# A change to a kernel

A Trainium2 kernel in raw Bass. Each change is traced through the code before it is run; then its result is given, and at the end why.

## The inputs

From the reference program:

~~~python
kernel_name = 'mk_decoder_preln_d1_seqx_r8_0c2698'
~~~

The reference program's inputs, by name, type and shape:

~~~text
x: float32 [4, 512, 128]
ctx_1024: float32 [4, 154, 128]
L0_attn_W_in: float32 [128, 512]
L0_attn_conv_w: float32 [256, 4]
L0_attn_conv_b: float32 [256]
L0_attn_W_xproj: float32 [256, 96]
L0_attn_W_dt: float32 [64, 256]
L0_attn_b_dt: float32 [256]
L0_attn_A_log: float32 [256, 16]
L0_attn_Dp: float32 [256]
L0_attn_W_out: float32 [256, 128]
L0_xattn_Wq1: float32 [16, 128, 8]
L0_xattn_bq1: float32 [16, 8]
L0_xattn_Wk1: float32 [16, 128, 8]
L0_xattn_bk1: float32 [16, 8]
L0_xattn_Wv1: float32 [16, 128, 8]
L0_xattn_bv1: float32 [16, 8]
L0_xattn_Wo1: float32 [128, 128]
L0_xattn_bo1: float32 [128]
L0_xattn_Wq2: float32 [16, 128, 8]
L0_xattn_bq2: float32 [16, 8]
L0_xattn_Wk2: float32 [16, 128, 8]
L0_xattn_bk2: float32 [16, 8]
L0_xattn_Wv2: float32 [16, 128, 8]
L0_xattn_bv2: float32 [16, 8]
L0_xattn_Wo2: float32 [128, 128]
L0_xattn_bo2: float32 [128]
L0_ffn_Wr: float32 [128, 8]
L0_ffn_br: float32 [8]
L0_ffn_W1: float32 [8, 128, 512]
L0_ffn_b1: float32 [8, 512]
L0_ffn_W2: float32 [8, 512, 128]
L0_ffn_b2: float32 [8, 128]
~~~

## The kernel

This version passes the check below. Parts that the changes do not touch are left out, as marked.

~~~python
from contextlib import ExitStack
import concourse.bass as bass
from concourse import mybir
FP32 = mybir.dt.float32
BF16 = mybir.dt.bfloat16
ALU = mybir.AluOpType
ACT = mybir.ActivationFunctionType
AX = mybir.AxisListType
P = 128
B, L, D = 4, 512, 128
T = L // P
DI, DT = 256, 2
RING = 3
N = 16
RANK = 64
CONV = 4
H, HD = 16, 8
SK, SKP = 154, 160
TAIL = SKP - P
PARTS = 3
PROD = PARTS * PARTS * HD
AUG = 96
KAUG = AUG + PARTS
GH = 4
E, FF = 8, 512
FC = FF // P
FIRST, REST = 9, 51
POOL_ONCE, DVE_ONCE = 33, 8
M_STAT, M_XN, M_CONV, M_BC, M_DT, M_YZ = 9, 13, 21, 26, 29, 33
A_STAT, A_XN, A_V1, A_NM, A_V2 = 9, 13, 17, (21, 34), 30
A_OUT = 39
F_STAT, F_XN, F_LOGITS, F_WT, F_ACC = 9, 13, 16, 23, 24
QK_BANK = (6, 5)
SCALE = float(HD) ** -0.5
NEG = -3.0e38
EPS = 1e-5
SNAP = 16
H1_RING = FC + 2
PT_HEADS = 6
CAUSAL = sum((L - P * j) for j in range(T))
PT_AT = [0, 512, 1024, 896]
PT_UNITS = [(0, 512, [0]), (512, 512, [1, 3]), (1024, 256, [2])]
class Batch:
    def __init__(self, turn, lead):
        self.turn, self.lead = turn, lead
        self.index = turn + lead
        self.first = isinstance(turn, int) and turn + lead == 0
class Signal:
    def __init__(self, nc, ctx, name, per_batch):
        self.name, self.per_batch = name, per_batch
        self.sem = ctx.enter_context(nc.semaphore(name))
        self.seen = 0
        self.here = 0
    def start(self):
        self.here = 0
    def at(self, b, k):
        return b.turn * self.per_batch + (b.lead * self.per_batch + k)
    def by(self, instruction, amount=1):
        instruction.then_inc(self.sem, amount)
        self.seen += amount
        self.here += amount
    def settle(self, engine, b, but=0):
        engine.wait_ge(self.sem, self.at(b, self.here - but))
def merge(*chains):
    placed = []
    for lead, chain in chains:
        total, at = sum(w for *_, w in chain), 0.0
        for name, k, w in chain:
            placed.append(((at + w / 2) / total, lead, name, k))
            at += w
    return [(lead, name, k) for _, lead, name, k in sorted(placed, key=lambda step: step[0])]
def decoder_kernel(nc, x, ctx_tokens, W_in, conv_w, conv_b, W_xproj, W_dt, b_dt, A_log, Dp, W_out,
                   Wq1, bq1, Wk1, bk1, Wv1, bv1, Wo1, bo1, Wq2, bq2, Wk2, bk2, Wv2, bv2, Wo2, bo2,
                   Wr, br, W1, b1, W2, b2, q_scratch, k_scratch, out):
    ctx = ExitStack()
    with ctx:
        def sb(name, shape, dt=FP32):
            return ctx.enter_context(nc.sbuf_tensor(name, shape, dt))
        signals = []
        def sig(name, per_batch):
            signals.append(Signal(nc, ctx, name, per_batch))
            return signals[-1]
        def once(name):
            return ctx.enter_context(nc.semaphore(name))
        w_in = sb("w_in", [P, 2 * DI])
        w_xp = sb("w_xp", [P, DT, AUG])
        w_bc = sb("w_bc", [P, DT, PARTS, 2 * N])
        w_dt = sb("w_dt", [AUG, DI])
        w_out = sb("w_out", [P, DT, D])
        cw = sb("cw", [P, DT, CONV])
        cb = sb("cb", [P, DT])
        bdt = sb("bdt", [P, DT])
        a_neg = sb("a_neg", [P, DT, N])
        a_log = sb("a_log", [P, DT, N])
        dp = sb("dp", [P, DT])
        wq, wk, wv, wo = ([sb(f"w{c}{i}", [P, D]) for i in (1, 2)] for c in "qkvo")
        bq, bk, bocol = ([sb(f"b{c}{i}", [P, 1]) for i in (1, 2)] for c in ("q", "k", "oc"))
        bvrow = [sb(f"bv{i}r", [P, D]) for i in (1, 2)]
        bo2row = sb("bo2r", [P, D])
        wr = sb("wr", [P, E])
        brrow = sb("brr", [P, E])
        w1 = sb("w1", [P, E, FF])
        w2 = sb("w2", [P, E, FC, D])
        b1c = sb("b1c", [P, E, FC])
        b2r = sb("b2r", [E, D])
        ident = sb("ident", [P, P])
        identb = sb("identb", [P, P], BF16)
        mask_q = sb("mask_q", [P, P], BF16)
        mask_k = sb("mask_k", [P, P], BF16)
        select = sb("select", [AUG, 2 * N], BF16)
        eps = sb("eps", [P, 1])
        prefer = sb("prefer", [P, E])
        x_tok = sb("x_tok", [P, T, D])
        mst = sb("mst", [P, T, 6])
        mmv = sb("mmv", [P, T, 2])
        mrs = sb("mrs", [P, T])
        xin = sb("xin", [P, DT, CONV - 1 + L])
        conv = sb("conv", [P, DT, L])
        sz = sb("sz", [P, DT, L])
        mxn = sz[:, 0, :].rearrange("p (t d) -> p t d", t=T)
        xc = sb("xc", [P, DT, L])
        bcs = sb("bcs", [AUG, L], BF16)
        bcm = sb("bcm", [AUG, L], BF16)
        spa = conv
        dts = sb("dts", [P, DT, L])
        u = sb("u", [P, DT, L])
        mxnT = u[:, 0, :]
        dA = sb("dA", [P, 2, DT, L])
        st = sb("st", [P, RING, DT, L])
        xdbl = st[0:AUG, RING - 1, 0, :]
        bcr = st[0:AUG, RING - 1, 1, :]
        ysum = yz = conv
        x1 = sb("x1", [P, T, D])
        ast = sb("ast", [P, T, 6])
        amv = sb("amv", [P, T, 2])
        ars = sb("ars", [P, T])
        axn = sb("axn", [P, T, D])
        axnT = sb("axnT", [P, L])
        ctok = sb("ctok", [P, 2, D])
        ctxT = sb("ctxT", [P, P])
        ctx4 = sb("ctx4", [P, GH, TAIL])
        ot = sb("ot", [P, GH, L])
        qp = ot[:, 0:3, :].bitcast(BF16).rearrange("p a (b t) -> p (a b) t", t=L).rearrange("p (i j) t -> p i j t", i=2)
        q_stack = sb("q_stack", [P, H, L], BF16)
        k_stack = sb("k_stack", [P, H, L], BF16)
        k2_stack = sb("k2_stack", [P, H, SKP], BF16)
        v1a = sb("v1a", [P, T, H, 32])
        v2a = sb("v2a", [P, H, 32])
        v2b = sb("v2b", [P, H, 32])
        negm = sb("negm", [P, T, H])
        nmr = sb("nmr", [P, T, H])
        nmp = sb("nmp", [P, T, PARTS, H], BF16)
        nmT = sb("nmT", [PARTS * H, L], BF16)
        pt = sb("pt", [P, PT_HEADS * CAUSAL])
        pth = pt[:, :].rearrange("p (s c) -> p s c", s=PT_HEADS)
        qf = pt[:, 0:2 * L].rearrange("p (i t) -> p i t", i=2)
        qr = pt[:, 2 * L:4 * L].rearrange("p (i t) -> p i t", i=2)
        orc = sb("orc", [P, T, H])
        otok = axn
        oT = axn[:, :, :].rearrange("p t d -> p (t d)")
        hT = axnT
        x2 = x1
        lg = sb("lg", [P, T, E])
        lmx = sb("lmx", [P, T])
        lex = sb("lex", [P, T, E])
        lsm = sb("lsm", [P, T])
        gate = sb("gate", [P, T])
        oneh = sb("oneh", [P, T, E])
        wte = sb("wte", [P, T, E])
        acc = sb("acc", [P, T, D])
        fst = sb("fst", [P, T, 6])
        fmv = sb("fmv", [P, T, 2])
        frs = sb("frs", [P, T])
        h1 = sb("h1", [P, H1_RING, L])
        fxn = h1[:, H1_RING - 1, :].rearrange("p (t d) -> p t d", t=T)
        fxnT = sb("fxnT", [P, L])
        wteT = h1[0:E, H1_RING - 1, :]
        def cross(g, n):
            at = ((GH + 1) * (g % 2) + n) * L
            return pt[:, at:at + L]
        ps = ctx.enter_context(nc.psum_tensor("ps", [P, 8, 512], FP32))
        loaded = once("loaded")
        loaded_rest = once("loaded_rest")
        pool_once = once("pool_once")
        dve_once = once("dve_once")
        act_once = once("act_once")
        turned = once("turned")
        SELF_MAX = []
        for i in range(T):
            per_bank = L // (P * (i + 1))
            SELF_MAX += [(i, h0, per_bank) for h0 in range(0, H, per_bank)]
        CROSS_MAX = [(i, h0, min(3, H - h0)) for i in range(T) for h0 in range(0, H, 3)]
        x_in = sig("x_in", 16)
        m_dve = sig("m_dve", M_YZ)
        m_rstd = sig("m_rstd", 2)
        m_xnt_ps = sig("m_xnt_ps", 1)
        m_xnt = sig("m_xnt", 1)
        m_xz = sig("m_xz", 4)
        m_xin = sig("m_xin", 2)
        m_silu = sig("m_silu", 2)
        m_xp_ps = sig("m_xp_ps", 2)
        m_xdbl = sig("m_xdbl", 1)
        m_dt_ps = sig("m_dt_ps", 2)
        m_soft = sig("m_soft", 4)
        b_bc = sig("b_bc", N)
        c_bc = sig("c_bc", N)
        decay = sig("decay", N)
        driven = sig("driven", N)
        scanned = sig("scanned", 2 * N)
        weighed = sig("weighed", N)
        summed = sig("summed", N)
        m_out_ps = sig("m_out_ps", 1)
        m_x1 = sig("m_x1", 1)
        ctx_in = sig("ctx_in", 32)
        a_dve = sig("a_dve", A_OUT)
        f_dve = sig("f_dve", F_ACC)
        a_x2 = sig("a_x2", 1)
        a_rstd = sig("a_rstd", 2)
        a_xnt_ps = sig("a_xnt_ps", 1)
        a_xnt = sig("a_xnt", 1)
        qk_ps = sig("qk_ps", 4)
        v_ps = sig("v_ps", 2)
        qk_act = sig("qk_act", 12)
        qk_parts = sig("qk_parts", 8)
        spilled = sig("spilled", 64)
        stacked = sig("stacked", 256)
        s_max_ps = sig("s_max_ps", len(SELF_MAX) + len(CROSS_MAX))
        s_max = sig("s_max", len(SELF_MAX) + len(CROSS_MAX))
        nm_ps = sig("nm_ps", 2)
        nm_sb = sig("nm_sb", 2)
        nm_in = sig("nm_in", 96)
        sc_ps = sig("sc_ps", 3 * H + 5 * H // GH)
        probs = sig("probs", 3 * H + 5 * H // GH)
        pv_ps = sig("pv_ps", 2 * H // GH)
        pv_sb = sig("pv_sb", 2 * H // GH)
        ot_ps = sig("ot_ps", 2 * T)
        o_tok = sig("o_tok", 2 * T)
        oT_ps = sig("oT_ps", 2)
        oT_sb = sig("oT_sb", 2)
        hT_ps = sig("hT_ps", 1)
        hT_sb = sig("hT_sb", 1)
        ct_ps = sig("ct_ps", 1)
        ct_sb = sig("ct_sb", 2)
        o2_ps = sig("o2_ps", 1)
        f_rstd = sig("f_rstd", 2)
        f_xnt_ps = sig("f_xnt_ps", 1)
        f_xnt = sig("f_xnt", 1)
        lg_ps = sig("lg_ps", 1)
        lg_exp = sig("lg_exp", 1)
        wt_ps = sig("wt_ps", 1)
        wt_sb = sig("wt_sb", 1)
        b2_ps = sig("b2_ps", 1)
        h1_ps = sig("h1_ps", E * FC)
        h1_act = sig("h1_act", E * FC)
        ye_ps = sig("ye_ps", E)
        ye_acc = sig("ye_acc", E)
        acc_free = sig("acc_free", 16)
        MAMBA = [("m_norm", 0, 5), ("m_norm2", 0, 4), ("m_in", 0, 5), ("m_conv", 0, 7), ("m_proj", 0, 8), ("m_soft", 0, 8)]
        for n in range(N):
            MAMBA += [("scan", n, 2)] + [("drive", n + 1, 2)] * (n + 1 < N) + [("weigh", n, 2)]
        MAMBA += [("m_out", 0, 4), ("m_out2", 0, 4)]
        ATTEND = [("a_norm", 0, 4), ("a_norm2", 0, 3), ("qkv", 0, 6), ("stack", 0, 12)]
        ATTEND += [("smax", g, 0.8) for g in range(len(SELF_MAX))] + [("negm", 0, 8)]
        ATTEND += [("exp", r, 0.8) for r in range(3 * H)] + [("pv", H // GH - 1, 4)]
        ATTEND += [("o_norm", 0, 4), ("q2", 0, 6), ("stack", 1, 12)]
        ATTEND += [("cmax", g, 0.8) for g in range(len(CROSS_MAX))] + [("negm", 1, 8)]
        ATTEND += [("cexp", r, 1) for r in range((GH + 1) * H // GH)] + [("cpv", H // GH - 1, 3)]
        ATTEND += [("o_norm", 1, 5), ("o_out", 0, 3)]
        FEED = [("f_norm", 0, 1), ("f_norm2", 0, 3), ("f_logits", 0, 3), ("up", 0, 2), ("f_logits2", 0, 3), ("up", 1, 2),
                ("f_route", 0, 4), ("up", 2, 2), ("f_bias", 0, 3), ("up", 3, 2)]
        for e in range(1, E + 1):
            for f in range(FC):
                FEED += [("up", FC * e + f, 1.5)] * (e < E)
                if f < 2:
                    FEED += [("down", T * (e - 1) + 2 * f, 1.5), ("down", T * (e - 1) + 2 * f + 1, 1.5)]
        FEED += [("store", 0, 1)]
        STEPS = merge((2, MAMBA), (1, ATTEND), (0, FEED))
        def walk(engine, steps, ahead=None):
            def turn(t, leads, copy=None):
                mine = [step for step in STEPS if step[0] in leads and step[1] in steps]
                for n, (lead, name, k) in enumerate(mine):
                    if n % SNAP == 0 and not isinstance(t, int) and not ahead:
                        engine.reg_mov(copy, t)
                        t = engine.snap(copy)
                    steps[name](Batch(t, lead), k)
            turn(-2, (2,))
            turn(-1, (2, 1))
            with engine.register("turn") as copy, engine.Fori(0, B - 2) as t:
                if ahead:
                    ahead(t)
                turn(t, (2, 1, 0), copy)
            turn(B - 2, (1, 0))
            turn(B - 1, (0,))
        ctx.enter_context(nc.allow_non_contiguous_dma(reason="biases go to partitions once"))
        block = ctx.enter_context(nc.Block())
        @block.sync
        def _(sp):
            first = [
                (w_in[:, :], W_in), (w_xp[:, :, :], W_xproj.rearrange("(d p) e -> p d e", p=P)),
                (w_dt[0:RANK, :], W_dt), (w_out[:, :, :], W_out.rearrange("(d p) e -> p d e", p=P)),
                (cw[:, :, :], conv_w.rearrange("(d p) k -> p d k", p=P)),
                (cb[:, :], conv_b.rearrange("(d p) -> p d", p=P)),
                (bdt[:, :], b_dt.rearrange("(d p) -> p d", p=P)),
                (a_log[:, :, :], A_log.rearrange("(d p) n -> p d n", p=P)),
                (dp[:, :], Dp.rearrange("(d p) -> p d", p=P)),
            ]
            rest = []
            for i, (q, k, v, o) in enumerate([(Wq1, Wk1, Wv1, Wo1), (Wq2, Wk2, Wv2, Wo2)]):
                for to, w in ((acc[:, 2 * i, :], q), (acc[:, 2 * i + 1, :], k), (wv[i][:, :], v)):
                    rest.append((to.rearrange("d (h e) -> d h e", h=H), w.rearrange("h d e -> d h e")))
                rest.append((wo[i][:, :], o))
            for i, (q, k, v, o) in enumerate([(bq1, bk1, bv1, bo1), (bq2, bk2, bv2, bo2)]):
                for e in range(HD):
                    rest.append((bq[i][e * H:(e + 1) * H, :], q[:, e:e + 1]))
                    rest.append((bk[i][e * H:(e + 1) * H, :], k[:, e:e + 1]))
                rest.append((bvrow[i][:, :], v.rearrange("h e -> (h e)").partition_broadcast(P)))
                rest.append((bocol[i][:, :], o.rearrange("(e o) -> e o", o=1)))
            rest += [
                (bo2row[:, :], bo2.partition_broadcast(P)), (wr[:, :], Wr), (brrow[:, :], br.partition_broadcast(P)),
                (w1[:, :, :], W1.rearrange("e h f -> h e f")),
                (w2[:, :, :, :], W2.rearrange("e (c p) h -> p e c h", p=P)),
                (b1c[:, :, :], b1.rearrange("e (c p) -> p e c", p=P)), (b2r[:, :], b2),
            ]
            assert len(first) == FIRST and len(rest) == REST
            def m_norm(b, _):
                if not b.first:
                    sp.wait_ge(a_dve.sem, a_dve.at(b, T + 1 - a_dve.per_batch))
                x_in.by(sp.dma_start(x_tok[:, :, :], x[b.index].rearrange("(t p) d -> p t d", p=P)), 16)
                if b.first:
                    for to, src in rest:
                        sp.dma_start(to, src).then_inc(loaded_rest, 16)
            def a_norm(b, _):
                sp.wait_ge(ct_ps.sem, ct_ps.at(b, 0))
                ctx_in.by(sp.dma_start(ctok[:, 0, :], ctx_tokens[b.index, 0:P, :]), 16)
                ctx_in.by(sp.dma_start(ctok[0:SK - P, 1, :], ctx_tokens[b.index, P:SK, :]), 16)
            def stack(b, a):
                width, ks = ((L, k_stack), (SK, k2_stack))[a]
                q_of = q_scratch.rearrange("j (e h) t -> (j e) h t", h=H)
                k_of = k_scratch.rearrange("j (e h) t -> (j e) h t", h=H)[:, :, 0:width]
                sp.wait_ge(qk_parts.sem, qk_parts.at(b, 4 * a + 3))
                spilled.by(sp.dma_start(q_scratch.rearrange("j r t -> r j t"), qp[:, 0, :, :]), 16)
                sp.wait_ge(qk_parts.sem, qk_parts.at(b, 4 * a + 4))
                spilled.by(sp.dma_start(k_scratch[:, :, 0:width].rearrange("j r t -> r j t"), qp[:, 1, :, 0:width]), 16)
                sp.wait_ge(sc_ps.sem, sc_ps.at(b, 3 * H * a))
                sp.wait_ge(spilled.sem, spilled.at(b, 32 * a + 32))
                rows = PARTS * HD
                for rep in range(PARTS):
                    at, turn, cut = rep * rows, rep * HD, (PARTS - rep) * HD
                    stacked.by(sp.dma_start(q_stack[at:at + rows, :, :], q_of), 16)
                    stacked.by(sp.dma_start(ks[at:at + cut, :, 0:width], k_of[turn:rows]), 16)
                    if rep:
                        stacked.by(sp.dma_start(ks[at + cut:at + rows, :, 0:width], k_of[0:turn]), 16)
                sp.wait_ge(stacked.sem, stacked.at(b, 128 * (a + 1)))
            def negm_rows(b, a):
                sp.wait_ge(nm_sb.sem, nm_sb.at(b, a + 1))
                for j in range(PARTS):
                    nm_in.by(sp.dma_start(q_stack[AUG + j:AUG + j + 1, :, :], nmT[j * H:(j + 1) * H, :]), 16)
            def store(b, _):
                sp.wait_ge(ye_acc.sem, ye_acc.at(b, E))
                acc_free.by(sp.dma_start(out[b.index].rearrange("(t p) d -> p t d", p=P), acc[:, :, :]), 16)
            def ahead(t):
                m, a, f = Batch(t, 2), Batch(t, 1), Batch(t, 0)
                values = [x[m.index].offset, out[f.index].offset, ctx_tokens[a.index, 0:P, :].offset, ctx_tokens[a.index, P:SK, :].offset]
                values = [v * 4 for v in values]
                values += [a_dve.at(m, T + 1 - a_dve.per_batch), ct_ps.at(a, 0), ye_acc.at(f, E)]
                for i in range(2):
                    values += [qk_parts.at(a, 4 * i + 3), qk_parts.at(a, 4 * i + 4), sc_ps.at(a, 3 * H * i), spilled.at(a, 32 * i + 32),
                               stacked.at(a, 128 * (i + 1)), nm_sb.at(a, i + 1)]
                for v in values:
                    sp.lower_val(v)
            for to, src in first:
                sp.dma_start(to, src).then_inc(loaded, 16)
            walk(sp, {"m_norm": m_norm, "a_norm": a_norm, "stack": stack, "negm": negm_rows, "store": store}, ahead)
            sp.wait_ge(acc_free.sem, acc_free.at(Batch(B, 0), 16))
        @block.gpsimd
        def _(pool):
            pool.memset(ident[:, :], 0.0).then_inc(pool_once, 1)
            pool.memset(mask_q[:, :], 0.0).then_inc(pool_once, 1)
            pool.memset(mask_k[:, :], 0.0).then_inc(pool_once, 1)
            pool.memset(select[:, :], 0.0).then_inc(pool_once, 1)
            pool.wait_ge(pool_once, 4)
            pool.affine_select(out=ident[:, :], in_=ident[:, :], compare_op=ALU.not_equal, fill=1.0,
                               base=0, pattern=[[-1, P]], channel_multiplier=1).then_inc(pool_once, 1)
            pool.affine_select(out=mask_q[:, :], in_=mask_q[:, :], compare_op=ALU.is_ge, fill=NEG,
                               base=0, pattern=[[-1, P]], channel_multiplier=1).then_inc(pool_once, 1)
            pool.affine_select(out=mask_k[:, :], in_=mask_k[:, :], compare_op=ALU.is_ge, fill=NEG,
                               base=0, pattern=[[1, P]], channel_multiplier=-1).then_inc(pool_once, 1)
            for j in range(PARTS):
                pool.affine_select(out=select[:, :], in_=select[:, :], compare_op=ALU.not_equal, fill=1.0,
                                   base=-2 * N * j, pattern=[[-1, 2 * N]], channel_multiplier=1).then_inc(pool_once, 1)
                pool.wait_ge(pool_once, 8 + j)
            for e in range(E):
                pool.memset(prefer[:, e:e + 1], float(E - e)).then_inc(pool_once, 1)
            for view in (v1a, v2a, v2b, q_stack, k_stack, k2_stack):
                pool.memset(view[(slice(None),) * len(view.shape)], 0.0).then_inc(pool_once, 1)
            pool.memset(ctx4[:, :, :], 0.0).then_inc(pool_once, 1)
            pool.wait_ge(pool_once, 25)
            ones = [v1a[:, :, :, HD:HD + 1], v2a[:, :, HD:HD + 1]]
            ones += [v2b[32 * c:32 * c + SK - P, :, :].rearrange("p (g c) x -> p g c x", c=GH)[:, :, c, HD:HD + 1] for c in range(GH)]
            ones += [k_stack[AUG:P, :, :], k2_stack[AUG:P, :, 0:SK]]
            for n, view in enumerate(ones):
                pool.memset(view, 1.0).then_inc(pool_once, 1)
                pool.wait_ge(pool_once, 26 + n)
            pool.wait_ge(loaded_rest, REST * 16)
            for i, to in enumerate((wq[0], wk[0], wq[1], wk[1])):
                if i == 3:
                    pool.wait_ge(turned, 3)
                copy = pool.tensor_copy(to[:, :].rearrange("d (e h) -> d h e", h=H),
                                        acc[:, i, :].rearrange("d (h e) -> d h e", h=H))
                copy.then_inc(*((turned, 1) if i < 3 else (acc_free.sem, 16)))
            def split(b, a):
                width = (L, SK)[a]
                for i, w in ((0, L), (1, width)):
                    pool.wait_ge(qk_act.sem, qk_act.at(b, 6 * a + 2 * i + 2))
                    pool.wait_ge(qk_parts.sem, qk_parts.at(b, 4 * a))
                    qk_parts.by(pool.tensor_tensor(qr[:, i, 0:w], qf[:, i, 0:w], qp[:, i, 0, 0:w], ALU.subtract))
                for i, w in ((0, L), (1, width)):
                    pool.wait_ge(qk_act.sem, qk_act.at(b, 6 * a + 5 + i))
                    qk_parts.by(pool.tensor_tensor(qp[:, i, 2, 0:w], qr[:, i, 0:w], qp[:, i, 1, 0:w], ALU.subtract))
            def add_state(b, n):
                if n == 0:
                    summed.start()
                else:
                    pool.wait_ge(weighed.sem, weighed.at(b, n + 1))
                    summed.settle(pool, b)
                    summed.by(pool.tensor_tensor(ysum[:, :, :], st[:, 0, :, :] if n == 1 else ysum[:, :, :],
                                                 st[:, n % RING, :, :], ALU.add), 2 if n == 1 else 1)
            walk(pool, {"weigh": add_state, "qkv": lambda b, _: split(b, 0), "q2": lambda b, _: split(b, 1)})
        @block.scalar
        def _(act):
            act.wait_ge(loaded, FIRST * 16)
            nc.scalar.activation(a_neg[:, :, :], a_log[:, :, :], ACT.Exp).then_inc(act_once, 1)
            nc.scalar.preload_act_table_set("natural_log_exp_and_others")
            act.wait_ge(dve_once, DVE_ONCE)
            act.wait_ge(pool_once, POOL_ONCE)
            def rstd(b, sig, mv, rs, have, at):
                act.wait_ge(have.sem, have.at(b, at))
                sig.by(nc.scalar.activation(rs[:, :], mv[:, :, 1], ACT.Ln, bias=eps[:, 0:1]))
                act.wait_ge(sig.sem, sig.at(b, 1))
                sig.by(nc.scalar.activation(rs[:, :], rs[:, :], ACT.Exp, scale=-0.5))
            def m_norm(b, _):
                rstd(b, m_rstd, mmv, mrs, m_dve, M_STAT)
            def m_in(b, _):
                act.wait_ge(m_xnt_ps.sem, m_xnt_ps.at(b, 1))
                m_xnt.by(nc.scalar.copy(mxnT[:, :], ps[:, 2, :]))
                for d in range(DT):
                    act.wait_ge(m_xz.sem, m_xz.at(b, d + 1))
                    m_xin.by(nc.scalar.copy(xin[:, d, CONV - 1:], ps[:, 2 + d, :]))
            def m_conv(b, _):
                act.wait_ge(m_xz.sem, m_xz.at(b, 4))
                act.wait_ge(m_dve.sem, m_dve.at(b, 0))
                m_silu.by(nc.scalar.activation(sz[:, :, :], ps[:, 2:4, :], ACT.Silu))
                act.wait_ge(m_dve.sem, m_dve.at(b, M_CONV))
                m_silu.by(nc.scalar.activation(xc[:, :, :], conv[:, :, :], ACT.Silu))
                nc.scalar.preload_act_table_set("natural_log_exp_and_others")
            def m_proj(b, _):
                act.wait_ge(m_xp_ps.sem, m_xp_ps.at(b, 1))
                m_xdbl.by(nc.scalar.copy(xdbl[:, :], ps[0:AUG, 2, :]))
            def m_softplus(b, _):
                for d in range(DT):
                    act.wait_ge(m_dt_ps.sem, m_dt_ps.at(b, d + 1))
                    m_soft.by(nc.scalar.activation(spa[:, d, :], ps[:, 2 + d, :], ACT.Abs, bias=bdt[:, d:d + 1]))
                act.wait_ge(m_soft.sem, m_soft.at(b, 2))
                m_soft.by(nc.scalar.activation(spa[:, :, :], spa[:, :, :], ACT.Exp, scale=-1.0))
                act.wait_ge(m_soft.sem, m_soft.at(b, 3))
                m_soft.by(nc.scalar.activation(spa[:, :, :], spa[:, :, :], ACT.Ln, bias=1.0))
            def scan(b, n):
                if n == 0:
                    act.wait_ge(m_dve.sem, m_dve.at(b, M_DT))
                act.wait_ge(scanned.sem, scanned.at(b, max(DT * (n - 1), 0)))
                for d in range(DT):
                    last = nc.scalar.activation(dA[:, n % 2, d, 1:], dts[:, d, 1:], ACT.Exp, scale=a_neg[:, d, n:n + 1])
                decay.by(last)
            def a_norm(b, _):
                rstd(b, a_rstd, amv, ars, a_dve, A_STAT)
            def qkv(b, _):
                act.wait_ge(a_xnt_ps.sem, a_xnt_ps.at(b, 1))
                a_xnt.by(nc.scalar.copy(axnT[:, :], ps[:, 4, :]))
                act.wait_ge(ct_ps.sem, ct_ps.at(b, 1))
                ct_sb.by(nc.scalar.copy(ctxT[:, :], ps[:, 5, 0:P]))
                ct_sb.by(nc.scalar.copy(ctx4[:, :, 0:SK - P], ps[:, 5, P:SK].unsqueeze(1).to_broadcast([P, GH, SK - P])))
                split(b, 0)
            def split(b, a):
                width = (L, SK)[a]
                if a == 0:
                    act.wait_ge(loaded_rest, REST * 16)
                for i, (w, bias) in enumerate(((L, bq[a]), (width, bk[a]))):
                    act.wait_ge(qk_ps.sem, qk_ps.at(b, 2 * a + i + 1))
                    act.wait_ge(qk_parts.sem, qk_parts.at(b, 4 * a))
                    qk_act.by(nc.scalar.activation(qf[:, i, 0:w], ps[:, QK_BANK[i], 0:w], ACT.Identity, bias=bias[:, 0:1]))
                    act.wait_ge(spilled.sem, spilled.at(b, 32 * a))
                    qk_act.by(nc.scalar.activation(qp[:, i, 0, 0:w], ps[:, QK_BANK[i], 0:w], ACT.Identity, bias=bias[:, 0:1]))
                for i, w in enumerate((L, width)):
                    act.wait_ge(qk_parts.sem, qk_parts.at(b, 4 * a + i + 1))
                    qk_act.by(nc.scalar.copy(qp[:, i, 1, 0:w], qr[:, i, 0:w]))
            def negm_rows(b, a):
                act.wait_ge(nm_ps.sem, nm_ps.at(b, a + 1))
                act.wait_ge(nm_in.sem, nm_in.at(b, 48 * a))
                nm_sb.by(nc.scalar.copy(nmT[:, :], ps[0:PARTS * H, 4, :]))
            def exp(b, r):
                h, (at, w, _) = r // 3, PT_UNITS[r % 3]
                act.wait_ge(pv_ps.sem, pv_ps.at(b, (h - PT_HEADS) // GH + 1 if h >= PT_HEADS else 0))
                act.wait_ge(sc_ps.sem, sc_ps.at(b, r + 1))
                probs.by(nc.scalar.activation(pth[:, h % PT_HEADS, at:at + w], ps[:, 4 + r % 2, 0:w], ACT.Exp, scale=SCALE))
            def cexp(b, m):
                g, r = m // (GH + 1), 3 * H + m
                act.wait_ge(pv_ps.sem, pv_ps.at(b, H // GH + g - 1))
                act.wait_ge(sc_ps.sem, sc_ps.at(b, r + 1))
                probs.by(nc.scalar.activation(cross(g, m % (GH + 1)), ps[:, 4 + r % 2, :], ACT.Exp, scale=SCALE))
            def o_norm(b, a):
                act.wait_ge(oT_ps.sem, oT_ps.at(b, a + 1))
                oT_sb.by(nc.scalar.copy(oT[:, :], ps[:, 4, :]))
            def q2(b, _):
                act.wait_ge(hT_ps.sem, hT_ps.at(b, 1))
                hT_sb.by(nc.scalar.activation(hT[:, :], ps[:, 5, :], ACT.Identity, bias=bocol[0][:, 0:1]))
                split(b, 1)
            def f_norm(b, _):
                rstd(b, f_rstd, fmv, frs, f_dve, F_STAT)
            def f_logits(b, _):
                act.wait_ge(f_xnt_ps.sem, f_xnt_ps.at(b, 1))
                f_xnt.by(nc.scalar.copy(fxnT[:, :], ps[:, 7, :]))
            def f_logits2(b, _):
                act.wait_ge(f_dve.sem, f_dve.at(b, F_LOGITS))
                lg_exp.by(nc.scalar.activation(lex[:, :, :], lg[:, :, :], ACT.Exp))
            def f_route(b, _):
                act.wait_ge(wt_ps.sem, wt_ps.at(b, 1))
                wt_sb.by(nc.scalar.copy(wteT[:, :], ps[0:E, 7, :]))
            def up(b, c):
                if c >= H1_RING:
                    act.wait_ge(ye_ps.sem, ye_ps.at(b, (c - H1_RING) // FC + 1))
                act.wait_ge(h1_ps.sem, h1_ps.at(b, c + 1))
                h1_act.by(nc.scalar.activation(h1[:, c % H1_RING, :], ps[:, c % 2, :], ACT.Relu,
                                               bias=b1c[:, c // FC, c % FC:c % FC + 1]))
            walk(act, {"m_norm": m_norm, "m_in": m_in, "m_conv": m_conv, "m_proj": m_proj, "m_soft": m_softplus, "scan": scan,
                  "a_norm": a_norm, "qkv": qkv, "negm": negm_rows, "exp": exp, "o_norm": o_norm,
                  "q2": q2, "cexp": cexp, "f_norm": f_norm, "f_logits": f_logits, "f_logits2": f_logits2, "f_route": f_route,
                  "up": up})
        @block.vector
        def _(dve):
# ... lines 540 to 550 left out
            def norm_stats(b, sig, src, st, mv, between):
                for t in range(T):
                    sig.by(nc.vector.bn_stats(st[:, t, :], src[:, t, :]))
                sig.settle(dve, b)
                sig.by(between())
                for t in range(T):
                    sig.by(nc.vector.bn_aggr(mv[:, t, :], st[:, t, :]))
                sig.settle(dve, b)
            def norm_scale(b, sig, have, src, mv, rs, to):
                dve.wait_ge(have.sem, have.at(b, 2))
                for t in range(T):
                    sig.by(nc.vector.tensor_scalar(to[:, t, :], src[:, t, :], mv[:, t, 0:1], rs[:, t:t + 1],
                                                   ALU.subtract, ALU.mult))
            def m_norm(b, _):
                m_dve.start()
                dve.wait_ge(x_in.sem, x_in.at(b, 16))
                norm_stats(b, m_dve, x_tok, mst, mmv,
                           lambda: nc.vector.memset(xin[:, :, 0:CONV - 1], 0.0))
            def m_norm2(b, _):
                norm_scale(b, m_dve, m_rstd, x_tok, mmv, mrs, mxn)
# ... lines 571 to 606 left out
            def drive(b, n):
                dve.wait_ge(b_bc.sem, b_bc.at(b, n + 1))
                dve.wait_ge(summed.sem, summed.at(b, max(n - RING + 1, 0)))
                driven.by(nc.vector.tensor_tensor(st[:, n % RING, :, :], u[:, :, :],
                                                  ps[:, 2, :].unsqueeze(1).to_broadcast([P, DT, L]), ALU.mult))
            def scan(b, n):
                dve.wait_ge(decay.sem, decay.at(b, n + 1))
                dve.wait_ge(driven.sem, driven.at(b, n + 1))
                for d in range(DT):
                    scanned.by(nc.vector.tensor_tensor_scan(st[:, n % RING, d, :], dA[:, n % 2, d, :], st[:, n % RING, d, :],
                                                            0.0, ALU.mult, ALU.add))
            def weigh(b, n):
                dve.wait_ge(c_bc.sem, c_bc.at(b, n + 1))
                dve.wait_ge(scanned.sem, scanned.at(b, DT * (n + 1)))
                weighed.by(nc.vector.tensor_tensor(st[:, n % RING, :, :], st[:, n % RING, :, :],
                                                   ps[:, 3, :].unsqueeze(1).to_broadcast([P, DT, L]), ALU.mult))
            def m_out(b, _):
                dve.wait_ge(summed.sem, summed.at(b, N))
                for d in range(DT):
                    m_dve.by(nc.vector.scalar_tensor_tensor(out=yz[:, d, :], in0=xc[:, d, :], scalar=dp[:, d:d + 1],
                                                            in1=ysum[:, d, :], op0=ALU.mult, op1=ALU.add))
                dve.wait_ge(m_silu.sem, m_silu.at(b, 1))
                m_dve.settle(dve, b)
                m_dve.by(nc.vector.tensor_tensor(yz[:, :, :], yz[:, :, :], sz[:, :, :], ALU.mult))
                assert m_dve.here == M_YZ
            def m_out2(b, _):
                dve.wait_ge(m_out_ps.sem, m_out_ps.at(b, 1))
                m_x1.by(nc.vector.tensor_tensor(x_tok[:, :, :], x_tok[:, :, :], ps[:, 2, :].rearrange("p (t d) -> p t d", t=T), ALU.add))
            def a_norm(b, _):
                a_dve.start()
                dve.wait_ge(m_x1.sem, m_x1.at(b, 1))
                if not b.first:
                    dve.wait_ge(f_dve.sem, f_dve.at(b, T + 1 - f_dve.per_batch))
                norm_stats(b, a_dve, x_tok, ast, amv, lambda: nc.vector.tensor_copy(x1[:, :, :], x_tok[:, :, :]))
                assert a_dve.here == A_STAT
            def a_norm2(b, _):
                norm_scale(b, a_dve, a_rstd, x1, amv, ars, axn)
                assert a_dve.here == A_XN
            def qkv(b, _):
                dve.wait_ge(loaded_rest, REST * 16)
                dve.wait_ge(v_ps.sem, v_ps.at(b, 1))
                dve.wait_ge(pv_ps.sem, pv_ps.at(b, 0))
                for t in range(T):
                    a_dve.by(nc.vector.tensor_tensor(v1a[:, t, :, 0:HD], ps[:, 4, t * P:(t + 1) * P].rearrange("p (h e) -> p h e", h=H),
                                                     bvrow[0][:, :].rearrange("p (h e) -> p h e", h=H), ALU.add))
                assert a_dve.here == A_V1
            def smax(b, g):
                i, h0, n = SELF_MAX[g]
                dve.wait_ge(s_max_ps.sem, s_max_ps.at(b, g + 1))
                s_max.by(nc.vector.tensor_reduce(negm[:, i, h0:h0 + n],
                                                 ps[:, 4 + g % 3, :].rearrange("p (c k) -> p c k", k=P * (i + 1))
                                                 if n * P * (i + 1) == L else ps[:, 4 + g % 3, 0:P * (i + 1)].unsqueeze(1),
                                                 AX.X, ALU.max, negate=True))
            def cmax(b, g):
                i, h0, n = CROSS_MAX[g]
                dve.wait_ge(s_max_ps.sem, s_max_ps.at(b, len(SELF_MAX) + g + 1))
                s_max.by(nc.vector.tensor_reduce(negm[:, i, h0:h0 + n],
                                                 ps[:, 4 + g % 3, 0:n * SK].rearrange("p (c k) -> p c k", k=SK),
                                                 AX.X, ALU.max, negate=True))
            def negm_rows(b, a):
                dve.wait_ge(s_max.sem, s_max.at(b, (len(SELF_MAX), len(SELF_MAX) + len(CROSS_MAX))[a]))
                a_dve.by(nc.vector.tensor_copy(nmp[:, :, 0, :], negm[:, :, :]))
                a_dve.settle(dve, b)
                a_dve.by(nc.vector.tensor_tensor(nmr[:, :, :], negm[:, :, :], nmp[:, :, 0, :], ALU.subtract))
                a_dve.settle(dve, b)
                a_dve.by(nc.vector.tensor_copy(nmp[:, :, 1, :], nmr[:, :, :]))
                a_dve.settle(dve, b)
                a_dve.by(nc.vector.tensor_tensor(nmp[:, :, 2, :], nmr[:, :, :], nmp[:, :, 1, :], ALU.subtract))
                a_dve.settle(dve, b)
                assert a_dve.here == A_NM[a]
            def take_pv(b, a, g):
                n = a * (H // GH) + g
                dve.wait_ge(pv_ps.sem, pv_ps.at(b, n + 1))
                dve.wait_ge(ot_ps.sem, ot_ps.at(b, T * a))
                pv_sb.by(nc.vector.tensor_copy(ot[:, g, :], ps[:, 6, :]))
            def exp(b, r):
                if r >= 3 * GH and r % (3 * GH) == 6:
                    take_pv(b, 0, r // (3 * GH) - 1)
            def cexp(b, m):
                if m > GH and m % (GH + 1) == 3:
                    take_pv(b, 1, m // (GH + 1) - 1)
            def o_norm(b, a):
                for i in range(T):
                    dve.wait_ge(ot_ps.sem, ot_ps.at(b, T * a + i + 1))
                    o = ps[:, 4 + i % 3, :].rearrange("p (h x) -> p h x", x=32)
                    a_dve.by(nc.vector.reciprocal(orc[:, i, :].unsqueeze(2), o[:, :, HD:HD + 1]))
                    a_dve.settle(dve, b)
                    o_tok.by(nc.vector.tensor_tensor(otok[:, i, :].rearrange("p (h e) -> p h e", h=H), o[:, :, 0:HD],
                                                     orc[:, i, :].unsqueeze(2).to_broadcast([P, H, HD]), ALU.mult))
            def o_out(b, _):
                dve.wait_ge(o2_ps.sem, o2_ps.at(b, 1))
                a_dve.by(nc.vector.tensor_tensor(x1[:, :, :], x1[:, :, :], ps[:, 5, :].rearrange("p (t d) -> p t d", t=T), ALU.add))
                a_dve.settle(dve, b)
                a_x2.by(nc.vector.tensor_tensor(x1[:, :, :], x1[:, :, :], bo2row[:, :].unsqueeze(1).to_broadcast([P, T, D]), ALU.add))
                assert a_dve.here == A_OUT
            def q2(b, _):
                dve.wait_ge(v_ps.sem, v_ps.at(b, 2))
                a_dve.by(nc.vector.tensor_tensor(v2a[:, :, 0:HD], ps[:, 4, 0:P].rearrange("p (h e) -> p h e", h=H),
# ... lines 705 to 713 left out
            def f_norm(b, _):
                f_dve.start()
                dve.wait_ge(a_x2.sem, a_x2.at(b, 1))
                dve.wait_ge(acc_free.sem, acc_free.at(b, 16))
                norm_stats(b, f_dve, x1, fst, fmv, lambda: nc.vector.tensor_copy(acc[:, :, :], x1[:, :, :]))
                assert f_dve.here == F_STAT
            def f_norm2(b, _):
                norm_scale(b, f_dve, f_rstd, acc, fmv, frs, fxn)
                assert f_dve.here == F_XN
            def route(b, part):
                chain = lambda ins: (f_dve.by(ins), f_dve.settle(dve, b))
                wide = lambda col: col[:, :].unsqueeze(2).to_broadcast([P, T, E])
                row = lambda r: r[:, :].unsqueeze(1).to_broadcast([P, T, E])
                if part == 0:
                    dve.wait_ge(lg_ps.sem, lg_ps.at(b, 1))
                    chain(nc.vector.tensor_tensor(lg[:, :, :], ps[:, 7, 0:T * E].rearrange("p (t e) -> p t e", t=T), row(brrow), ALU.add))
                    chain(nc.vector.tensor_reduce(lmx[:, :], lg[:, :, :], AX.X, ALU.max))
                    chain(nc.vector.tensor_tensor(lg[:, :, :], lg[:, :, :], wide(lmx), ALU.subtract))
                    assert f_dve.here == F_LOGITS
                elif part == 1:
                    chain(nc.vector.tensor_scalar(oneh[:, :, :], lg[:, :, :], 0.0, None, ALU.is_equal))
                    chain(nc.vector.tensor_tensor(oneh[:, :, :], oneh[:, :, :], row(prefer), ALU.mult))
                    chain(nc.vector.tensor_reduce(lmx[:, :], oneh[:, :, :], AX.X, ALU.max))
                    chain(nc.vector.tensor_tensor(oneh[:, :, :], oneh[:, :, :], wide(lmx), ALU.is_equal))
                    dve.wait_ge(lg_exp.sem, lg_exp.at(b, 1))
                    chain(nc.vector.tensor_reduce(lsm[:, :], lex[:, :, :], AX.X, ALU.add))
                    chain(nc.vector.reciprocal(gate[:, :], lsm[:, :]))
                    chain(nc.vector.tensor_tensor(wte[:, :, :], oneh[:, :, :], wide(gate), ALU.mult))
                    assert f_dve.here == F_WT
                else:
                    dve.wait_ge(b2_ps.sem, b2_ps.at(b, 1))
                    chain(nc.vector.tensor_tensor(acc[:, :, :], acc[:, :, :], ps[:, 7, :].rearrange("p (t d) -> p t d", t=T), ALU.add))
                    assert f_dve.here == F_ACC
            def add_expert(b, n):
                if n % T < T - 1:
                    return
                e = n // T
                dve.wait_ge(ye_ps.sem, ye_ps.at(b, e + 1))
# ... lines 752 to 758 left out
            walk(dve, {"m_norm": m_norm, "m_norm2": m_norm2, "m_conv": m_conv, "m_proj": m_proj, "m_soft": m_softplus, "scan": scan,
                  "drive": drive, "weigh": weigh, "m_out": m_out, "m_out2": m_out2,
                  "a_norm": a_norm, "a_norm2": a_norm2, "qkv": qkv, "smax": smax, "negm": negm_rows, "exp": exp,
                  "pv": lambda b, g: take_pv(b, 0, g), "o_norm": o_norm, "q2": q2, "cmax": cmax, "cexp": cexp,
                  "cpv": lambda b, g: take_pv(b, 1, g), "o_out": o_out,
                  "f_norm": f_norm, "f_norm2": f_norm2, "f_logits2": lambda b, _: route(b, 0),
                  "f_route": lambda b, _: route(b, 1), "f_bias": lambda b, _: route(b, 2), "down": add_expert})
        @block.tensor
        def _(pe):
# ... lines 768 to 771 left out
            def tr(to, src, n=P):
                return nc.tensor.transpose(to, src, ident[0:n, 0:n])
            def m_norm(b, _):
                pe.wait_ge(m_dve.sem, m_dve.at(b, M_XN))
                pe.wait_ge(m_x1.sem, m_x1.at(b, 0))
                for t in range(T):
                    last = tr(ps[:, 2, t * P:(t + 1) * P], mxn[:, t, :])
                m_xnt_ps.by(last)
            def m_in(b, _):
                pe.wait_ge(m_xnt.sem, m_xnt.at(b, 1))
                for c in range(2 * DT):
                    if c >= DT:
                        pe.wait_ge(m_xin.sem, m_xin.at(b, c - DT + 1))
                    m_xz.by(mm(ps[:, 2 + c % DT, :], w_in[:, c * P:(c + 1) * P], mxnT[:, :], start=True, stop=True))
# ... lines 786 to 799 left out
            def m_softplus(b, _):
                pe.wait_ge(m_dve.sem, m_dve.at(b, M_BC))
                spread_b(b, 0)
            def spread_b(b, n):
                if n == 0:
                    pe.wait_ge(m_soft.sem, m_soft.at(b, 2))
                    pe.wait_ge(m_dve.sem, m_dve.at(b, M_DT))
                pe.wait_ge(driven.sem, driven.at(b, n))
                b_bc.by(mm(ps[:, 2, :], select[:, n:n + 1].to_broadcast([AUG, P]), bcs[:, :], start=True, stop=True))
            def scan(b, n):
                if n == 0:
                    pe.wait_ge(m_dve.sem, m_dve.at(b, M_DT))
                pe.wait_ge(weighed.sem, weighed.at(b, n))
                c_bc.by(mm(ps[:, 3, :], select[:, N + n:N + n + 1].to_broadcast([AUG, P]), bcs[:, :], start=True, stop=True))
            def m_out(b, _):
                pe.wait_ge(m_dve.sem, m_dve.at(b, M_YZ))
                for t in range(T):
                    for d in range(DT):
                        last = mm(ps[:, 2, t * P:(t + 1) * P], yz[:, d, t * P:(t + 1) * P], w_out[:, d, :],
                                  start=(d == 0), stop=(d == DT - 1))
                m_out_ps.by(last)
            def a_norm2(b, _):
                pe.wait_ge(a_dve.sem, a_dve.at(b, A_XN))
                pe.wait_ge(a_x2.sem, a_x2.at(b, 0))
                for t in range(T):
                    last = tr(ps[:, 4, t * P:(t + 1) * P], axn[:, t, :])
                a_xnt_ps.by(last)
                pe.wait_ge(ctx_in.sem, ctx_in.at(b, 32))
                tr(ps[:, 5, 0:P], ctok[:, 0, :])
                ct_ps.by(tr(ps[:, 5, P:SK], ctok[0:SK - P, 1, :], SK - P))
            def qkv(b, _):
                pe.wait_ge(loaded_rest, REST * 16)
                pe.wait_ge(acc_free.sem, 16)
                pe.wait_ge(a_xnt.sem, a_xnt.at(b, 1))
                qk_ps.by(mm(ps[:, QK_BANK[0], :], wq[0][:, :], axnT[:, :], start=True, stop=True))
                for t in range(T):
                    last = mm(ps[:, 4, t * P:(t + 1) * P], axnT[:, t * P:(t + 1) * P], wv[0][:, :], start=True, stop=True)
                v_ps.by(last)
                pe.wait_ge(ct_sb.sem, ct_sb.at(b, 2))
                qk_ps.by(mm(ps[:, QK_BANK[1], :], wk[0][:, :], axnT[:, :], start=True, stop=True))
            def smax(b, g):
                i, h0, per = SELF_MAX[g]
                w = P * (i + 1)
                if g == 0:
# ... lines 844 to 855 left out
                s_max_ps.by(last)
            def cmax(b, g):
                i, h0, n = CROSS_MAX[g]
                if g == 0:
                    pe.wait_ge(stacked.sem, stacked.at(b, 256))
# ... lines 861 to 863 left out
                else:
                    pe.wait_ge(s_max.sem, s_max.at(b, len(SELF_MAX) + g - 2))
                for m in range(n):
                    last = mm(ps[:, 4 + g % 3, m * SK:(m + 1) * SK], q_stack[0:AUG, h0 + m, i * P:(i + 1) * P],
                              k2_stack[0:AUG, h0 + m, 0:SK], start=True, stop=True)
                s_max_ps.by(last)
            def negm_rows(b, a):
                pe.wait_ge(a_dve.sem, a_dve.at(b, A_NM[a]))
                for i in range(T):
                    last = mm(ps[0:PARTS * H, 4, i * P:(i + 1) * P], nmp[:, i, :, :].rearrange("p j h -> p (j h)"), identb[:, :],
                              start=True, stop=True)
                nm_ps.by(last)
            def times_v(b, g, tiles=range(T)):
                if tiles[0] == 0:
                    pe.wait_ge(probs.sem, probs.at(b, 3 * GH * (g + 1)))
                    pe.wait_ge(pv_sb.sem, pv_sb.at(b, g))
                for j in tiles:
                    for c in range(GH):
                        last = mm(ps[32 * c:32 * c + 32, 6, j * P:L], v1a[:, j, GH * g + c, :],
                                  pth[:, (GH * g + c) % PT_HEADS, PT_AT[j]:PT_AT[j] + L - j * P], start=(j == 0), stop=(j == T - 1))
                if tiles[-1] == T - 1:
                    pv_ps.by(last)
            def exp(b, r):
                h, (base, _, tiles) = r // 3, PT_UNITS[r % 3]
                if r >= 3 * GH and 3 <= r % (3 * GH) < 3 + T:
# ... lines 889 to 898 left out
                firsts = ps[:, 4 + r % 2, :].rearrange("p (n q) -> p n q", q=P)
                firsts = firsts[:, 0:1, :] if len(tiles) == 1 else firsts[:, 0:T:T - 1, :]
                last = mm(firsts, identb[:, :], mask_k[:, :].unsqueeze(1).to_broadcast([P, len(tiles), P]),
                          start=False, stop=True)
                sc_ps.by(last)
            def times_v2(b, g, parts=(0, 1)):
# ... lines 905 to 909 left out
                if parts[-1] == 1:
                    for c in range(GH):
                        last = mm(ps[32 * c:32 * c + 32, 6, :], v2b[:, GH * g + c, :], cross(g, GH), start=False, stop=True)
                    pv_ps.by(last)
            def cexp(b, m):
                g, n = m // (GH + 1), m % (GH + 1)
                r = 3 * H + m
# ... lines 917 to 930 left out
                sc_ps.by(last)
            def o_norm(b, a):
                pe.wait_ge(pv_sb.sem, pv_sb.at(b, (a + 1) * H // GH))
                pe.wait_ge(probs.sem, probs.at(b, (3 * H, 3 * H + (GH + 1) * H // GH)[a]))
# ... lines 935 to 943 left out
                oT_ps.by(last)
            def o_out(b, _):
                pe.wait_ge(oT_sb.sem, oT_sb.at(b, 2))
                for i in range(T):
                    last = mm(ps[:, 5, i * P:(i + 1) * P], oT[:, i * P:(i + 1) * P], wo[1][:, :], start=True, stop=True)
                o2_ps.by(last)
            def q2(b, _):
                pe.wait_ge(oT_sb.sem, oT_sb.at(b, 1))
                hT_ps.by(mm(ps[:, 5, :], wo[0][:, :], oT[:, :], start=True, stop=True))
# ... lines 953 to 959 left out
            def f_norm2(b, _):
                pe.wait_ge(f_dve.sem, f_dve.at(b, F_XN))
                for t in range(T):
                    last = tr(ps[:, 7, t * P:(t + 1) * P], fxn[:, t, :])
                f_xnt_ps.by(last)
            def f_logits(b, _):
                pe.wait_ge(f_xnt.sem, f_xnt.at(b, 1))
                for t in range(T):
                    last = mm(ps[:, 7, t * E:(t + 1) * E], fxnT[:, t * P:(t + 1) * P], wr[:, :], start=True, stop=True)
                lg_ps.by(last)
            def f_route(b, _):
                pe.wait_ge(f_dve.sem, f_dve.at(b, F_WT))
                for t in range(T):
                    last = mm(ps[0:E, 7, t * P:(t + 1) * P], wte[:, t, :], ident[:, :], start=True, stop=True)
                wt_ps.by(last)
            def f_bias(b, _):
                pe.wait_ge(wt_sb.sem, wt_sb.at(b, 1))
                for t in range(T):
                    last = mm(ps[:, 7, t * P:(t + 1) * P], wteT[:, t * P:(t + 1) * P], b2r[:, :], start=True, stop=True)
                b2_ps.by(last)
            def up(b, c):
                e, f = c // FC, c % FC
                if c >= 2:
                    pe.wait_ge(h1_act.sem, h1_act.at(b, c - 1))
                h1_ps.by(mm(ps[:, c % 2, :], w1[:, e, f * P:(f + 1) * P], fxnT[:, :], start=True, stop=True))
# ... lines 985 to 996 left out
            walk(pe, {"m_norm2": m_norm, "m_in": m_in, "m_proj": m_proj, "m_soft": m_softplus, "scan": scan,
                      "drive": spread_b, "m_out": m_out, "a_norm2": a_norm2, "qkv": qkv, "smax": smax, "negm": negm_rows, "exp": exp, "pv": times_v,
                      "o_norm": o_norm, "q2": q2, "cmax": cmax, "cexp": cexp, "cpv": times_v2, "o_out": o_out,
                      "f_norm2": f_norm2, "f_logits": f_logits, "f_route": f_route, "f_bias": f_bias, "up": up, "down": down})
        for s in signals:
            assert s.seen == 3 * s.per_batch, (s.name, s.seen, s.per_batch)
_INS = ["x", "ctx_1024", "L0_attn_W_in", "L0_attn_conv_w", "L0_attn_conv_b", "L0_attn_W_xproj", "L0_attn_W_dt",
# ... lines 1004 to 1008 left out
def kernel(**inputs):
# ... lines 1010 to 1015 left out
    for name in _INS:
        a = _np.ascontiguousarray(inputs[name])
        arrays[f"in_{name}"] = a
        args.append(nc.dram_tensor(f"in_{name}", a.shape, _mybir.dt.from_np(a.dtype), kind="ExternalInput").ap())
    for name in ("q_scratch", "k_scratch"):
        args.append(nc.dram_tensor(name, (PARTS, P, L), _mybir.dt.bfloat16, kind="Internal").ap())
    args.append(nc.dram_tensor("out_x", (B, L, D), _mybir.dt.float32, kind="ExternalOutput").ap())
    decoder_kernel(nc, *args)
    return _run(nc, [arrays], core_ids=[0]).results[0]["out_x"]
~~~

## The check

Each version is built for the chip and then run in the instruction-level simulator with its race detector on. The run must end, and the outputs must be finite and agree with the reference within bounds. A version can fail by a data race, a semaphore race, a deadlock, NaN or inf, wrong values, a read of memory that it has not written, or a refusal by the build. The simulator fills memory that was never written with NaN and refuses most reads of bytes that still belong to an earlier tile.

## Change 1, to the kernel above

~~~diff
--- before.py
+++ after.py
@@ -61,14 +61,21 @@
         self.here += amount
     def settle(self, engine, b, but=0):
         engine.wait_ge(self.sem, self.at(b, self.here - but))
-def merge(*chains):
-    placed = []
-    for lead, chain in chains:
-        total, at = sum(w for *_, w in chain), 0.0
-        for name, k, w in chain:
-            placed.append(((at + w / 2) / total, lead, name, k))
+def merge(main, *others):
+    lead, chain = main
+    placed = [(i + 0.5, lead, name, k) for i, (name, k, *_) in enumerate(chain)]
+    for n, (lead, other) in enumerate(others):
+        rooms = [step[2 + n] for step in chain]
+        total, at = sum(w for *_, w in other), 0.0
+        i, before = 0, 0.0
+        for name, k, w in other:
+            wanted = (at + w / 2) / total * sum(rooms)
+            while before + rooms[i] < wanted:
+                before += rooms[i]
+                i += 1
+            placed.append((i + (wanted - before) / rooms[i], lead, name, k))
             at += w
-    return [(lead, name, k) for _, lead, name, k in sorted(placed, key=lambda step: step[0])]
+    return [step[1:] for step in sorted(placed, key=lambda step: step[0])]
 def decoder_kernel(nc, x, ctx_tokens, W_in, conv_w, conv_b, W_xproj, W_dt, b_dt, A_log, Dp, W_out,
                    Wq1, bq1, Wk1, bk1, Wv1, bv1, Wo1, bo1, Wq2, bq2, Wk2, bk2, Wv2, bv2, Wo2, bo2,
                    Wr, br, W1, b1, W2, b2, q_scratch, k_scratch, out):
@@ -259,13 +266,13 @@
         for n in range(N):
             MAMBA += [("scan", n, 2)] + [("drive", n + 1, 2)] * (n + 1 < N) + [("weigh", n, 2)]
         MAMBA += [("m_out", 0, 4), ("m_out2", 0, 4)]
-        ATTEND = [("a_norm", 0, 4), ("a_norm2", 0, 3), ("qkv", 0, 6), ("stack", 0, 12)]
-        ATTEND += [("smax", g, 0.8) for g in range(len(SELF_MAX))] + [("negm", 0, 8)]
-        ATTEND += [("exp", r, 0.8) for r in range(3 * H)] + [("pv", H // GH - 1, 4)]
-        ATTEND += [("o_norm", 0, 4), ("q2", 0, 6), ("stack", 1, 12)]
-        ATTEND += [("cmax", g, 0.8) for g in range(len(CROSS_MAX))] + [("negm", 1, 8)]
-        ATTEND += [("cexp", r, 1) for r in range((GH + 1) * H // GH)] + [("cpv", H // GH - 1, 3)]
-        ATTEND += [("o_norm", 1, 5), ("o_out", 0, 3)]
+        ATTEND = [("a_norm", 0, 3, 2), ("a_norm2", 0, 2, 2), ("qkv", 0, 5, 5), ("stack", 0, 15, 16)]
+        ATTEND += [("smax", g, 0.15, 0.05) for g in range(len(SELF_MAX))] + [("negm", 0, 8, 8)]
+        ATTEND += [("exp", r, 0.1, 0.7) for r in range(3 * H)] + [("pv", H // GH - 1, 2, 3)]
+        ATTEND += [("o_norm", 0, 4, 3), ("q2", 0, 5, 5), ("stack", 1, 15, 16)]
+        ATTEND += [("cmax", g, 0.25, 0.1) for g in range(len(CROSS_MAX))] + [("negm", 1, 8, 8)]
+        ATTEND += [("cexp", r, 0.3, 0.7) for r in range((GH + 1) * H // GH)] + [("cpv", H // GH - 1, 2, 2)]
+        ATTEND += [("o_norm", 1, 4, 3), ("o_out", 0, 2, 2)]
         FEED = [("f_norm", 0, 1), ("f_norm2", 0, 3), ("f_logits", 0, 3), ("up", 0, 2), ("f_logits2", 0, 3), ("up", 1, 2),
                 ("f_route", 0, 4), ("up", 2, 2), ("f_bias", 0, 3), ("up", 3, 2)]
         for e in range(1, E + 1):
@@ -274,7 +281,7 @@
                 if f < 2:
                     FEED += [("down", T * (e - 1) + 2 * f, 1.5), ("down", T * (e - 1) + 2 * f + 1, 1.5)]
         FEED += [("store", 0, 1)]
-        STEPS = merge((2, MAMBA), (1, ATTEND), (0, FEED))
+        STEPS = merge((1, ATTEND), (0, FEED), (2, MAMBA))
         def walk(engine, steps, ahead=None):
             def turn(t, leads, copy=None):
                 mine = [step for step in STEPS if step[0] in leads and step[1] in steps]
~~~

### Trace

1. Hunks in order.
 - `merge`: ATTEND becomes the main chain at positions `i + 0.5`. The other chains are laid into "rooms", `step[2]` for the first other chain and `step[3]` for the second.
 - `ATTEND`: each tuple gets two room widths in place of one weight. Names, `k` values and order stay.
 - `STEPS = merge((1, ATTEND), (0, FEED), (2, MAMBA))`: argument order only; leads stay 2, 1, 0.
 - No buffer, bank, semaphore, shape or wait is edited. What changes is how each engine's in-order stream interleaves the three chains.

2. Does the new `merge` run and keep each chain's order? The main unpack `(name, k, *_)` accepts 4-tuples. FEED and MAMBA remain 3-tuples for `for name, k, w in other`. FEED is n=0, so it reads `step[2]`; MAMBA is n=1, so it reads `step[3]`.
 Lengths: SELF_MAX has 4+8+16+16 = 44 entries, CROSS_MAX 4*6 = 24.
 FEED rooms: 25 + 6.6 + 8 + 4.8 + 2 + 24 + 6 + 8 + 6 + 2 + 6 = 98.4.
 MAMBA rooms: 25 + 2.2 + 8 + 33.6 + 3 + 24 + 2.4 + 8 + 14 + 2 + 5 = 127.2.
 FEED weight: 25 + 42 + 48 + 1 = 116. MAMBA weight: 37 + 94 + 8 = 139.
 Last FEED step `store`: 115.5/116*98.4 = 97.98, inside the `o_out` room (96.4 to 98.4). Last MAMBA step `m_out2`: 137/139*127.2 = 125.4, inside `o_out` (125.2 to 127.2). The index `i` therefore never passes the list. `wanted` grows by about 0.8 or more between steps, so rounding cannot swap two steps of one chain. `return [step[1:] ...]` gives `(lead, name, k)`, as `walk` expects.

3. Cross-chain waits inside one turn are where a new order could deadlock. First: `a_norm` on the vector engine has `dve.wait_ge(f_dve.sem, f_dve.at(b, T + 1 - f_dve.per_batch))`. With b at lead 1, this wants 5 increments from `f_norm` of lead 0, issued in the same turn by the same engine. If `a_norm` came first, that engine would wait on itself. Position of `f_norm`: 0.5/116*98.4 = 0.424 in a room of 3, so 0.141. Position of `a_norm`: 0.5. `f_norm` is first.

4. Second: SP's `m_norm` has `sp.wait_ge(a_dve.sem, a_dve.at(b, T + 1 - a_dve.per_batch))`, lead 2 wanting 5 increments of lead 1's `a_norm` in the same turn. The vector engine's own `m_norm` then waits on `x_in`. Position of `m_norm`: 2.5/139*127.2 = 2.288; room 0 is 2 wide, so i=1 and (2.288-2)/2 = 0.144, giving 1.144. That is after `a_norm` (0.5) and before `a_norm2` (1.5). The order f_norm, a_norm, m_norm survives, by a reasonable margin.
 SP emits `a_norm` before `m_norm`; its wait `ct_ps.at(b, 0)` concerns the batch before, transposed in the previous turn. It does not hold up the x load.

5. Other waits between chains reach back a turn. `m_x1.at(b, 1)` in `a_norm` comes from `m_out2` of the previous turn. `a_x2.at(b, 1)` in `f_norm` comes from `o_out` of the previous turn. `acc_free.at(b, 16)` in `f_norm` comes from the previous `store`, or for batch 0 from the Pool copy `else (acc_free.sem, 16)`. SP's `store` blocks SP on `ye_acc` 8, but it sits at the end of the turn, with all `down` steps before it.

6. Could an intra-chain wait point at a later step of its chain, so that a foreign step now placed between closes a cycle? Trial values:
 - MAMBA: vector `scan` n wants `decay` n+1 (same step) and `driven` n+1 (an earlier step). `drive` n wants `summed` n-2, reached by Pool's `weigh` n-3, since n=1 adds 2. PE `scan` n wants `weighed` n, from `weigh` n-1. All are earlier or same step.
 - ATTEND: activation `exp` r=18 (h=6) wants `pv_ps` 1. The PE window `3 <= r % (3 * GH) < 3 + T` covers r=15 to 18, so group 0 can close in that same step; h=10 at r=30 matches group 1 likewise. SP `stack` 1 wants `sc_ps` 48, after all 48 exp steps. `negm` passes vector, PE, activation, SP within one step.
 - FEED: activation `up` 6 wants `ye_ps` 1. The list gives up4, down0, down1, up5, down2, down3, up6. `up` 10 wants 2, after down7.
 Printed waits therefore go to the same or an earlier step in the global list, so any merge that keeps chain order and steps 3 and 4 is free of cycles. Bodies of add_expert, cexp, cmax, down, exp, kernel, m_conv, m_proj, m_softplus, o_norm, q2, smax and times_v2 are partly or wholly left out; none is altered.

7. Does any ordering between engines rest on the old interleaving, giving a race? Printed PSUM use: MAMBA banks 2 and 3, ATTEND 4, 5 and 6, FEED 0, 1 and 7. The Trainium skill says two engines in one bank and quadrant at once collide, so disjoint banks per chain matter; the merge leaves them disjoint. A PE accumulation such as `up` between pieces of another chain's group hits a different bank, and a first matmul clears bits only over its own bank.
 Shared SBUF: `x_tok` is guarded by x_in, m_x1 and a_dve 5; `x1` by a_x2 and f_dve 5. The fifth increment in `norm_stats` is the `between` copy, posted after the four stats are settled, so both readers have finished. `acc` is guarded by acc_free. Other aliases (`pt`/`qf`, `ot`/`qp`, `h1`/`fxn`, `conv`/`yz`) stay within one chain.

8. First loads: `loaded_rest` is awaited in activation `split` a=0, vector `qkv` and PE `qkv`, all run at turn -1. FEED first runs at turn 0, so `b1c`, `wr` and `brrow` are covered. The rest loads go out in SP `m_norm` at turn -2, so Pool's preamble wait is met before any ATTEND step.

9. Counters: `start`, `here` and asserts such as `a_dve.here == A_NM[a]` belong to one chain's signal, emitted in chain order. Totals remain `3 * s.per_batch`. Thresholds are unaffected.

10. Activation tables: `preload_act_table_set` follows both Silu calls in one `m_conv` body, which no foreign step can enter. Exp and Ln of other chains run on either side with that set restored.

11. Registers: `if n % SNAP == 0` renews the turn value each 16 steps of an engine; windows now hold a different mix. Runs of `smax` are denser with one wait each, while the opening window on the vector engine is heavier in settles. SP computes the same set in `ahead`. The printed lines show no limit that this exceeds; some builder risk remains.

12. Weighing: the riskiest change is the placing of `m_norm` against `a_norm`, and of `a_norm` against `f_norm`. Positions 0.141, 0.5 and 1.144 close both. No race, wrong threshold or moved read was found, so the forecast is a pass, with register pressure as the residual doubt.

Verdict before the run: it passes the check (chance of passing: 90 in 100).

### Result

The version passed the check.

## Why change 1 passed

A near version deadlocked:

~~~text
DeadlockException: Deadlock detected!
simulate(): machine quiescent with 18 timeline(s) still parked — deadlock:
  Core 0: DVE waits for an instruction of its own.
  The program has branches, so an instruction said to be still to come may never run.
  Core 0: DVE is stuck at I-3135 (BNStats, kernel.py:560): f_dve (Sem129) is 0 and must be >= 5. DVE I-3160 (BNStats, kerne
~~~

From that version to this one:

~~~diff
--- before.py
+++ after.py
@@ -64,5 +64,5 @@
 def merge(main, *others):
     lead, chain = main
-    placed = [(float(i), lead, name, k) for i, (name, k, *_) in enumerate(chain)]
+    placed = [(i + 0.5, lead, name, k) for i, (name, k, *_) in enumerate(chain)]
     for n, (lead, other) in enumerate(others):
         rooms = [step[2 + n] for step in chain]
~~~

The edit changes only how each engine's in-order stream interleaves three chains, so the danger is a wait on a step placed later on the same engine. The tightest case is in vector `a_norm`: `dve.wait_ge(f_dve.sem, f_dve.at(b, T + 1 - f_dve.per_batch))`. At turn 0 the lead-1 batch needs `f_dve` 5, and only lead 0's `f_norm`, on the same engine and in the same turn, posts it. So `f_norm` must sort before `a_norm`. This rule comes from the code, and the message confirms it.

`f_norm` lands at 0.5/116*98.4 = 0.424, which in a room of 3 is 0.141. The line `placed = [(i + 0.5, lead, name, k) ...` puts `a_norm` at 0.5, after it.

The near version's `float(i)` put `a_norm` at 0.0, ahead of `f_norm`. DVE then stopped at I-3135, a BNStats, with `f_dve` at 0 and needing 5: "DVE waits for an instruction of its own."

The second such pair also holds. SP's `m_norm` wants five `a_dve` increments of the same turn's `a_norm`, and vector `m_norm` waits on that load; `m_norm` sits at 1.144, after 0.5.

On a chip. No chip run of this version is shown, and a pass in the simulator leaves that open.

The trace in hindsight. The forecast was right. Step 3 decided it, with step 4 for the second pair; their positions 0.141, 0.5 and 1.144 recount correctly.

Step 6, "reached by Pool's `weigh` n-3", is false at n=3: `weigh` 0 only calls `summed.start()`, so the needed count of 1 comes from `weigh` 1, still earlier than `drive` 3.

Step 8, "met before any ATTEND step", is too broad: SP's `a_norm` waits only on `ct_ps` and may issue its context loads before `loaded_rest` is full. It does hold for vector `a_norm`, which needs `m_x1` and so Pool's `weigh` steps, issued after that wait.

Step 6's account of `exp` and `down` rested partly on left-out lines. Step 11's register doubt was a guess; the pass settles it for this build and run.

To carry over. When a merge reorders chains that share in-order engines, compute the positions of every pair in which one chain waits on another within the same turn, and check that the posting step sorts first.
